# A change to a kernel

A Trainium2 kernel in raw Bass. Each change is traced through the code before it is run; then its result is given, and at the end why.

## The inputs

The reference program's inputs, by name, type and shape:

~~~text
x: float32 [50000, 256]
src: int32 [50000]
dst: int32 [50000]
edge_attr_20: float32 [50000, 20]
edge_attr_3: float32 [50000, 3]
edge_attr_64: float32 [50000, 64]
edge_weight: float32 [50000]
L0_gnn_W: float32 [256, 256]
L0_gnn_b: float32 [256]
L1_gnn_W: float32 [256, 256]
L1_gnn_a_src: float32 [8, 32]
L1_gnn_a_dst: float32 [8, 32]
L1_gnn_edge_W: float32 [256, 3]
L1_gnn_edge_b: float32 [256]
L1_gnn_bias: float32 [256]
L2_gnn_W_fc: float32 [256, 256]
L2_gnn_W_e: float32 [64, 256]
L2_gnn_attn_h: float32 [8, 32]
L2_gnn_attn_e: float32 [8, 32]
L2_gnn_attn_t: float32 [8, 32]
L2_gnn_bias: float32 [8, 32]
L3_gnn_Wf1: float32 [20, 256]
L3_gnn_bf1: float32 [256]
L3_gnn_Wf2: float32 [256, 256]
L3_gnn_bf2: float32 [256]
L3_gnn_Wu1: float32 [256, 256]
L3_gnn_bu1: float32 [256]
L3_gnn_Wu2: float32 [256, 256]
L3_gnn_bu2: float32 [256]
L3_gnn_gamma: float32 [256]
L3_gnn_beta: float32 [256]
~~~

## The kernel

This version passes the check below. Parts that the changes do not touch are left out, as marked.

~~~python
from contextlib import ExitStack
import concourse.bass as bass
from concourse import mybir
P = 128
D = 256
H = 8
HD = D // H
HW = HD + 1
VW = H * HW
SW = VW + H
TW = SW + H
XW = D + 8
DW = D + 2 * H
K = D // P
# ... lines 15 to 23 left out
def signal(stage, s):
    sems, _, dmas = stage
    return sems[s if dmas else 0]
def done(stage, i, s, back=0):
    sems, slots, dmas = stage
    if dmas:
        return sems[(s - back) % slots], (i + ((s - back) // slots + 1)) * (16 * dmas)
    return sems[0], i * slots + (s - back + 1)
def total(stage, rounds):
    sems, slots, dmas = stage
    return [(sem, rounds * (16 * dmas if dmas else slots)) for sem in sems]
def total_of(stage, count):
    sems, slots, dmas = stage
    return [(sem, len(range(s, count, slots)) * 16 * dmas) if dmas else (sem, count) for s, sem in enumerate(sems)]
def written(count, slots, stages):
    for t in range(count + max(lag for _, lag in stages)):
        for stage, lag in stages:
            if 0 <= t - lag < count:
                stage((t - lag) // slots, (t - lag) % slots)
def unrolled(rounds, slots, stages):
    written(rounds * slots, slots, stages)
def build(nc, N, x, src, dst, dst_prev, dst_next, ew, rbfT, attr3T, attr64T, w0T, b0, w1T, w1, a1, encW, bias1,
          wfc, wfcT, ah, ae, weT, bias2, wf1, bf1, wf2, bf2, wu1, bu1, wu2, bu2, gamma, beta, out):
    C = x.shape[1]
    NP = P * C
# ... lines 49 to 54 left out
    def semaphore(name):
        return nc.alloc_semaphore(fresh(name))
    def stage_of(name, slots, dmas=0):
        return [semaphore(f"{name}{s}") for s in range(slots if dmas else 1)], slots, dmas
    def sbuf(name, shape, dt):
        return nc.sbuf_tensor(fresh(name), shape, dt)
    def psum(name, shape, dt):
        return nc.psum_tensor(fresh(name), shape, dt)
    def hold(e, sem, value):
        if isinstance(value, int) and value <= 0:
            return
        e.wait_ge(sem, value)
    def dram(name, rows, width):
        return nc.dram_tensor(name, (rows, width), F32).ap()
    def nodes(t):
        return t[0:NP, :].rearrange("(p c) d -> p c d", p=P)
# ... lines 71 to 74 left out
    A = [dram(f"A{t}", NP + P, D) for t in range(3)]
    HT = nc.dram_tensor("HT", (P, K, C * P), F32).ap()
    with ExitStack() as keep:
# ... lines 78 to 91 left out
        ident, before, earlier, chain, chainT, penT = [sb(n, [P, P]) for n in ("ident", "before", "earlier", "chain", "chainT", "penT")]
        epsc = sb("epsc", [P, 1])
# ... lines 94 to 98 left out
        zero = sb("zero", [P, SW])
# ... lines 100 to 134 left out
        def setup():
            with ExitStack() as ctx:
                def tmp(name, shape, dt=F32):
                    return ctx.enter_context(sbuf(name, shape, dt))
                def sem(name):
                    return semaphore(name)
# ... lines 141 to 146 left out
                W = 2 * C
                assert W <= 1024 and C < 512
                empty, frees, empties = [tmp(n, [P, C]) for n in ("empty", "frees", "empties")]
# ... lines 150 to 183 left out
                QZ = 4
                wide_zero = tmp("wide_zero", [P, QZ * D])
                deg, ok, dinv, sq = tmp("deg", [P, C]), tmp("ok", [P, C]), tmp("dinv", [P, C]), tmp("sq", [P, C])
                degr, okr, root = tmp("degr", [P, C]), tmp("okr", [P, C]), tmp("root", [P, C])
# ... lines 188 to 204 left out
                loaded, zeroed, iotas, prep, tr, folds, filled, widened, placed, emptied = [sem(n) for n in (
# ... lines 206 to 211 left out
                loads += [(t[:], b.to_broadcast([P, D])) for t, b in ((b0s, b0), (b1s, bias1), (b2s, bias2), (bf2s, bf2))]
                loads += [(t[:], b) for t, b in ((bf1s, bf1), (bu1s, bu1), (bu2s, bu2), (gms, gamma), (bts, beta))]
                NL = 16 * len(loads)
                fills = [(t[NP:NP + P, :], zero[:, 0:D]) for t in A]
                fills += [(t[NP:NP + P, :], zero[:, 0:D]) for t in (S0, S1)] + [(S[NP:NP + P, :], zero[:, :])]
                with nc.Block() as block:
                    @block.sync
                    def _(e):
                        for to, frm in loads:
                            e.dma_start(to, frm).then_inc(loaded, 16)
                        e.wait_ge(zeroed, 2)
# ... lines 223 to 231 stand in the diff
                        e.memset(wide_zero[:], 0.0).then_inc(zeroed, 1)
                        e.memset(degs[:], 0.0).then_inc(iotas, 1)
                        e.memset(ident[:], 0.0).then_inc(iotas, 1)
                        e.memset(before[:], 1.0).then_inc(iotas, 1)
                        e.memset(epsc[:], EPS).then_inc(iotas, 1)
                        e.iota(cols[:], pattern=[[1, C]], base=0, channel_multiplier=0, allow_small_or_imprecise_dtypes=True).then_inc(iotas, 1)
# ... lines 238 to 318 left out
                    def _(e):
                        e.wait_ge(prep, 25)
                        e.wait_ge(iotas, 13)
                        e.transpose(psT[:], firstf[:].to_broadcast([P, P]), ident[:]).then_inc(tr, 1)
# ... lines 323 to 331 left out
                        mm.then_inc(folds, 1)
                        e.wait_ge(freed, 1)
                        e.matmul(psB[:, 4:5], before[:], frees[:, C - 1:C], start=True, stop=True)
                with nc.Block() as block:
                    NS = 4
                    R = C // NS
                    listing = sem("listing")
# ... lines 339 to 344 stand in the diff
                        n = [0]
                        def link(ins):
                            n[0] += 1
                            ins.then_inc(listing, 1)
                            e.wait_ge(listing, n[0])
                        def list_free(t):
# ... lines 351 to 395 left out
                with nc.Block() as block:
                    clamped, rooted, based, carried = sem("clamped"), sem("rooted"), sem("based"), sem("carried")
                    DEG, NUMBER, LEAD, ROW = 3, 8, 17, 26
                    @block.vector
                    def _(e):
# ... lines 401 to 415 left out
                        e.wait_ge(rooted, 1)
# ... lines 417 to 444 left out
                        e.wait_ge(rooted, 2)
# ... lines 446 to 467 left out
                    def _(e):
                        e.wait_ge(clamped, DEG)
                        e.activation(dinv[:], deg[:], ACT.Sqrt).then_inc(rooted, 1)
                        e.wait_ge(clamped, ROW)
                        e.activation(root[:], degr[:], ACT.Sqrt).then_inc(rooted, 1)
                with nc.Block() as block:
# ... lines 474 to 477 left out
                    joint, there, shift = tmp("joint", [P, 2, C]), tmp("there", [P, W]), tmp("lshift", [P, W])
# ... lines 479 to 543 left out
                    def _(e):
# ... lines 545 to 549 left out
                        for turn, (j, y) in enumerate(((FREE, EMPTY), (EMPTY, FREE))):
# ... lines 551 to 554 left out
                            mm.then_inc(assembled, 1)
                            e.wait_ge(copied, turn + 1)
                            if turn:
                                e.wait_ge(taken, turn)
                            for v in range(2):
                                for h in range(2):
                                    mm = e.matmul(psL[v][h][:, 0:C], ohT[y][h][:], joint[:, v, :], start=True, stop=True)
# ... lines 562 to 572 stand in the diff
            W = (XW, D)[hop]
            with ExitStack() as ctx:
                G, NS = 2, 7
                R = C // (G * NS)
                tiles = lambda n, w, dt=F32: [ctx.enter_context(sbuf(f"{n}{s}", [P, G, w], dt)) for s in range(NS)]
                rows, xe, sums = tiles("rows", W), tiles("xe", D), tiles("sums", D)
                f1, f2, half = tiles("f1", 1), tiles("f2", 1), tiles("half", 1)
                gathered, stored, held = stage_of("gathered", NS, G), stage_of("stored", NS, 1), stage_of("held", NS, 1)
                weighed, squared, weighted, scaled, summed = (stage_of(n, NS) for n in (
                    "weighed", "squared", "weighted", "scaled", "summed"))
                steps, started, listing, bounded = [semaphore(n) for n in ("steps", "started", "listing", "bounded")]
                with nc.Block() as block:
                    @block.sync
                    def _(e):
                        def load(i, s):
                            hold(e, *done(summed, i, s, NS))
                            e.dma_start(xe[s][:], nodes(XE)[:, bass.ds(C - (i * NS + s + 1) * G, G), :]).then_inc(signal(held, s), 16)
                        def keep_rows(i, s):
                            hold(e, *done(scaled, i, s))
                            e.dma_start(nodes(XE)[:, bass.ds(C - (i * NS + s + 1) * G, G), :], xe[s][:]).then_inc(signal(held, s), 16)
                        def store(i, s):
                            c = bass.ds(C - (i * NS + s + 1) * G, G)
                            hold(e, *done(summed, i, s))
                            e.dma_start(nodes(S_hop)[:, c, :], sums[s][:]).then_inc(signal(stored, s), 16)
                        unrolled(R, NS, ([(load, 0)] if hop else [(keep_rows, 2)]) + [(store, NS - 1)])
                        for sem, value in total(stored, R) + total(held, R):
# ... lines 599 to 627 left out
                    def _(e):
# ... lines 629 to 639 left out
                        def square(i, s):
                            c = bass.ds(C - (i * NS + s + 1) * G, G)
                            hold(e, *done(weighed, i, s))
                            e.scalar_tensor_tensor(w_from[:, c], rows[s][:, :, D], 0.5, f1[s][:, :, 0], ALU.mult, ALU.mult)
                            e.tensor_tensor(half[s][:, :, 0], half[s][:, :, 0], g_dst[:, c], ALU.add).then_inc(signal(squared, s), 1)
# ... lines 645 to 661 left out
                        def mix(i, s):
# ... lines 663 to 668 left out
                        def add(i, s):
                            hold(e, *done(scaled, i, s))
                            hold(e, *done(stored, i, s, NS))
                            for k in reversed(range(G)):
                                last = sums[s][:, k + 1, :] if k < G - 1 else sums[(s - 1) % NS][:, 0, :]
                                ins = e.scalar_tensor_tensor(sums[s][:, k, :], last, follows[:, bass.ds(C - (i * NS + s + 1) * G + k, 1)],
                                                             rows[s][:, k, 0:D], ALU.mult, ALU.add)
                                if k:
                                    ins.then_inc(steps, 1)
                                    e.wait_ge(steps, (i * NS + s) * (G - 1) + G - k)
                            ins.then_inc(signal(summed, s), 1)
                            hold(e, *done(summed, i, s))
                        unrolled(R, NS, [(mix, 0), (add, 0)] if hop else [(weigh, 0), (square, 0), (weight, 0), (add, 2), (list_rows, 0)])
                with nc.Block() as block:
                    own, ps = ctx.enter_context(sbuf("own", [P, D], F32)), ctx.enter_context(psum("psC", [P, D], F32))
                    fetched, cleared, carried, fixed, put = [semaphore(n) for n in ("fetched", "cleared", "carried", "fixed", "put")]
# ... lines 685 to 701 left out
        def norm_of(ctx, NS, G, z, y):
            t = lambda n, w: [ctx.enter_context(sbuf(f"{n}{s}", [P, G, w], F32)) for s in range(NS)]
            row_stats, mean_var, sd, rsd, shift = t("row_stats", 6), t("mean_var", 2), t("sd", 1), t("rsd", 1), t("shift", 1)
            measured, rooted, inverted, folded, recip = (
                stage_of(n, NS) for n in ("measured", "rooted", "inverted", "folded", "recip"))
            def ln_stats(e, i, s, complete):
                hold(e, *done(complete, i, s))
                for k in range(G):
                    ins = e.bn_stats(row_stats[s][:, k, :], z[s][:, k, :])
                ins.then_inc(signal(folded, s), 1)
            def ln_measure(e, i, s):
                hold(e, *done(folded, i, s))
                for k in range(G):
                    ins = e.bn_aggr(mean_var[s][:, k, :], row_stats[s][:, k, :])
                ins.then_inc(signal(measured, s), 1)
            def ln_root(e, i, s):
                hold(e, *done(measured, i, s))
                e.activation(sd[s][:, :, 0], mean_var[s][:, :, 1], ACT.Sqrt, bias=epsc[:]).then_inc(signal(rooted, s), 1)
            def ln_invert(e, i, s):
                hold(e, *done(rooted, i, s))
                e.reciprocal(rsd[s][:, :, 0], sd[s][:, :, 0]).then_inc(signal(recip, s), 1)
            def ln_shift(e, i, s):
                hold(e, *done(recip, i, s))
                e.scalar_tensor_tensor(shift[s][:, :, 0], mean_var[s][:, :, 0], -1.0, rsd[s][:, :, 0], ALU.mult, ALU.mult)\
                    .then_inc(signal(inverted, s), 1)
            def ln_apply(e, i, s, finished):
                hold(e, *done(inverted, i, s))
                for k in range(G):
# ... lines 730 to 735 stand in the diff
                N = C // G
                ring = lambda n, w, slots: [ctx.enter_context(sbuf(f"{n}{s}", [P, G, w], F32)) for s in range(slots)]
                rows, xe, sums, xt = [ring(n, D, NH) for n in ("rows", "xe", "sums", "xt")]
                xb, z, xo, yt, rT, xT, tt = [ring(n, w, NS) for n, w in (("xb", D), ("z", D), ("xo", D), ("yt", D), ("rT", D), ("xT", D), ("tt", TW))]
                own, fxt, fy, fz, fo, frT, fxT, ftt = xe[0][:, 0, :], xe[0][:, 1, :], yt[0][:, 0, :], z[0][:, 0, :], xo[0][:, 0, :], rT[0][:, 0, :], xT[0][:, 0, :], tt[0][:, 0, :]
                fstats, fmv, fsd, frsd, fshift = [ctx.enter_context(sbuf(n, [P, w], F32)) for n, w in (
                    ("fstats", 6), ("fmv", 2), ("fsd", 1), ("frsd", 1), ("fshift", 1))]
                banks = ctx.enter_context(ExitStack())
                bank = lambda n, w: banks.enter_context(psum(n, [P, w], F32))
                psR, psZ, psX, psV = [[bank(f"{n}{j}", 512) for j in range(2)] for n in ("psR", "psZ", "psX", "psV")]
                gathered, taken, held, kept = stage_of("gathered", NH, G), stage_of("taken", NH, G), stage_of("held", NH, 1), stage_of("kept", NH, 1)
                stored, stored_t = stage_of("stored", NS, 1), stage_of("stored_t", NS, 1)
                scaled, summed, mixed, biased, rectified, turned, copied, product, joined, normed, turnedx, copiedx, tabled, evened = (
                    stage_of(n, NS) for n in ("scaled", "summed", "mixed", "biased", "rectified", "turned", "copied", "product", "joined",
                                              "normed", "turnedx", "copiedx", "tabled", "evened"))
                steps, started, ones = semaphore("steps"), semaphore("started"), semaphore("ones")
                ln_stats, ln_measure, ln_root, ln_invert, ln_shift, ln_apply = norm_of(ctx, NS, G, z, xo)
                def ran(stage, t):
                    return stage[0][0], t + 1
                def came(stage, t):
                    sems, slots, dmas = stage
# ... lines 757 to 764 left out
                MIX, TURN, PRODUCT, ADD = 1, 2, 3, 4
                APPLY, TURNX, TABLE = 5, 6, 7
# ... lines 767 to 771 left out
                with nc.Block() as block:
                    @block.sync
                    def _(e):
                        def load(t):
                            hold(e, *ran(summed, t - NH))
                            e.dma_start(xe[t % NH][:], nodes(XE)[:, columns(t), :]).then_inc(arrival(held, t), 16)
                        def keep_sums(t):
                            hold(e, *ran(summed, t))
                            e.dma_start(nodes(S1)[:, columns(t), :], sums[t % NH][:]).then_inc(arrival(kept, t), 16)
# ... lines 781 to 784 left out
                    def _(e):
# ... lines 786 to 790 left out
                        def take(t):
# ... lines 792 to 799 left out
                    def _(e):
# ... lines 801 to 814 left out
                        def add_hop(t):
# ... lines 816 to 823 left out
                            ins.then_inc(signal(summed, 0), 1)
                        def mix(t):
# ... lines 826 to 832 left out
                        def add_bias(t):
                            e.tensor_tensor(xb[t % NS][:], xt[t % NH][:], b0s[:].rearrange("p (g d) -> p g d", g=1).to_broadcast([P, G, D]), ALU.add)\
                                .then_inc(signal(biased, 0), 1)
                        def add(t):
                            hold(e, *ran(normed, t - NS))
                            hold(e, *ran(product, t))
                            hold(e, *ran(biased, t))
                            e.tensor_tensor(z[t % NS][:], psZ[t % 2][:].rearrange("p (g d) -> p g d", g=G), xb[t % NS][:], ALU.add)\
                                .then_inc(signal(joined, 0), 1)
# ... lines 842 to 845 left out
                    def _(e):
# ... lines 847 to 855 left out
                        def apply(t):
                            hold(e, *came(stored, t - NS))
                            hold(e, *ran(turnedx, t - NS))
                            ln_apply(e, *divmod(t, NS), normed)
                        def store(t):
                            hold(e, *ran(normed, t))
                            e.dma_start(nodes(X1)[:, columns(t), :], xo[t % NS][:]).then_inc(arrival(stored, t), 16)
# ... lines 863 to 874 left out
                        def store_table(t):
                            hold(e, *ran(evened, t))
                            e.dma_start(nodes(T1)[:, columns(t), :], tt[t % NS][:]).then_inc(arrival(stored_t, t), 16)
# ... lines 878 to 884 left out
                    def _(e):
                        def turn(a, ps, finished):
# ... lines 887 to 889 left out
                            mm.then_inc(signal(finished, 0), 1)
# ... lines 891 to 914 left out
                with nc.Block() as block:
                    banks.close()
                    psC, psR1, psZ1, psX1, psV1 = [ctx.enter_context(psum(n, [P, 512], F32)) for n in ("psC", "psR1", "psZ1", "psX1", "psV1")]
                    fetched, brought, cleared, carried, fx, acted, multiplied, put = [semaphore(n) for n in (
# ... lines 919 to 952 left out
                    def _(e):
                        e.wait_ge(fx, 2)
                        e.activation(fy[:], fy[:], ACT.Relu, scale=fix_half[:]).then_inc(acted, 1)
# ... lines 956 to 958 left out
                        e.activation(fsd[:], fmv[:, 1:2], ACT.Sqrt, bias=epsc[:]).then_inc(acted, 1)
                        e.wait_ge(fx, 8)
                        e.activation(fo[:], fz[:], ACT.Identity, bias=fshift[:], scale=frsd[:]).then_inc(acted, 1)
# ... lines 962 to 967 left out
                    def _(e):
                        e.matmul(psC[:, 0:D], chainT[:], sums[(N - 1) % NH][:, 0, :], start=True, stop=True).then_inc(carried, 1)
# ... lines 970 to 985 left out
        def layer_nodes(layer):
            xin, at_i = ((x.rearrange("p c d -> (p c) d"), input_i), (X1, turn_i), (X2, None))[layer]
            xout = nodes((X1, X2, X3)[layer])
            table = layer < 2
            with ExitStack() as ctx:
                G, NS = 2, 4
                R = C // (G * NS)
                tiles = lambda n, w: [ctx.enter_context(sbuf(f"{n}{s}", [P, G, w], F32)) for s in range(NS)]
                sums_table = S if layer else S1
                xt, st, xb, z, xo = tiles("xt", D), tiles("st", sums_table.shape[1]), tiles("xb", D), tiles("z", D), tiles("xo", D)
                yt, rT = (tiles("yt", D), tiles("rT", D)) if layer == 0 else (None, None)
                xT, tt = (tiles("xT", D), tiles("tt", TW)) if table else (None, None)
                bank = lambda n, w: ctx.enter_context(psum(n, [P, w], F32))
                psR = [bank(f"psR{j}", G * D) for j in range(2)] if layer == 0 else None
                psZ = [bank(f"psZ{j}", G * D) for j in range(2)] if layer == 0 else None
                psX = [bank(f"psX{j}", G * D) for j in range(2)] if table else None
                psV = [bank(f"psV{j}", 512) for j in range(2)] if table else None
# ... lines 1003 to 1006 left out
                taken = stage_of("taken", NS, G if layer < 2 else 1)
                names = "combined weighed cut biased mixed rectified turned copied product summed normed turnedx copiedx tabled evened".split()
                st_ = {n: stage_of(n, NS) for n in names}
                loaded, stored = stage_of("loaded", NS, 1), stage_of("stored", NS, 1)
                stored_t = stage_of("stored_t", NS, 1 + layer % 2)
                ones, spread_bias = semaphore("ones"), semaphore("spread_bias")
# ... lines 1013 to 1019 stand in the diff
                        def load(i, s):
                            c = bass.ds(i * (G * NS) + s * G, G)
                            hold(e, *done(st_["mixed"], i, s, NS))
                            e.dma_start(st[s][:], nodes(sums_table)[:, c, :]).then_inc(signal(loaded, s), 16)
                            if layer == 2:
                                hold(e, *done(st_["biased"], i, s, NS))
                                e.dma_start(xt[s][:], nodes(xin)[:, c, :]).then_inc(signal(taken, s), 16)
                        unrolled(R, NS, [(load, 0)])
# ... lines 1028 to 1040 left out
                    def _(e):
                        bias = (b0s, b1s, b2s)[layer]
                        if layer:
                            e.tensor_copy(psBias[:], bias[:]).then_inc(spread_bias, 1)
                            e.wait_ge(spread_bias, 1)
                            bias = psBias
                        def add_bias(i, s):
# ... lines 1048 to 1054 left out
                        def combine(i, s):
# ... lines 1056 to 1058 left out
                        def invert_weights(i, s):
                            hold(e, *done(st_["combined"], i, s))
                            e.reciprocal(den[s], den[s]).then_inc(signal(st_["weighed"], s), 1)
                        def cut(i, s):
                            hold(e, *done(st_["weighed"], i, s))
                            own = islast[:, bass.ds(i * (G * NS) + s * G, G)].rearrange("p (g h) -> p g h", h=1).to_broadcast([P, G, H])
                            e.tensor_tensor(den[s], den[s], own, ALU.mult).then_inc(signal(st_["cut"], s), 1)
                        def mix(i, s):
# ... lines 1067 to 1075 left out
                            hold(e, *done(st_["cut"], i, s))
                            hold(e, *done(st_["summed"], i, s, 2))
                            v = st[s][:, :, 0:VW].rearrange("p g (h w) -> p g h w", h=H)
                            e.tensor_tensor(psMix[s % 2][:].rearrange("p (g h d) -> p g h d", g=G, h=H), v[:, :, :, 0:HD],
                                            den[s].rearrange("p g (h w) -> p g h w", w=1).to_broadcast([P, G, H, HD]), ALU.mult)\
                                .then_inc(signal(st_["mixed"], s), 1)
                        def add(i, s):
                            if layer == 0:
                                hold(e, *done(st_["normed"], i, s, NS))
                                hold(e, *done(st_["product"], i, s))
                                more = psZ[s % 2][:].rearrange("p (g d) -> p g d", g=G)
                            else:
                                hold(e, *done(st_["normed"], i, s, NS))
# ... lines 1089 to 1095 stand in the diff
                                     (lambda i, s: ln_measure(e, i, s), ADD)] + ([(cut, 0), (mix, 0)] if layer else []))
                    @block.scalar
                    def _(e):
                        def rectify(i, s):
                            hold(e, *done(st_["mixed"], i, s))
                            for k in range(G):
                                ins = e.activation(yt[s][:, k, :], yt[s][:, k, :], ACT.Relu,
                                                   scale=m_half[:, bass.ds(i * (G * NS) + (s * G + k), 1)])
# ... lines 1104 to 1120 left out
                        def apply(i, s):
                            hold(e, *done(stored, i, s, NS))
                            if table:
                                hold(e, *done(st_["turnedx"], i, s, NS))
                            ln_apply(e, i, s, st_["normed"])
                        def store(i, s):
                            c = bass.ds(i * (G * NS) + s * G, G)
                            hold(e, *done(st_["normed"], i, s))
                            e.dma_start(xout[:, c, :], xo[s][:]).then_inc(signal(stored, s), 16)
                        def store_table(i, s):
                            c = bass.ds(i * (G * NS) + s * G, G)
                            hold(e, *done(st_["evened"], i, s))
                            if layer == 0:
                                e.dma_start(nodes(T1)[:, c, :], tt[s][:]).then_inc(signal(stored_t, s), 16)
                            else:
# ... lines 1136 to 1142 stand in the diff
                        unrolled(R, NS, stages)
                        for sem, value in total(stored, R) + (total(stored_t, R) if table else []):
                            e.wait_ge(sem, value)
                    @block.tensor
                    def _(e):
                        def turn(i, s, a, ps, finished):
# ... lines 1149 to 1151 left out
                            mm.then_inc(signal(finished, s), 1)
# ... lines 1153 to 1176 left out
                        stages = [(turn_r, TURN), (product, PRODUCT)] if layer == 0 else []
                        if table:
                            stages += [(turn_x, TURNX), (tabulate, TABLE)]
                        if stages:
                            unrolled(R, NS, stages)
        def attention_edges(layer):
            with ExitStack() as ctx:
                G, NS = QA, 4
                N = C // G
                tiles = lambda n, w, dt=F32, p=P: [ctx.enter_context(sbuf(f"{n}{s}", [p, G, w], dt)) for s in range(NS)]
                table, at_i = (T1, index_i[:, 1, :]) if layer == 1 else (T2, index_i[:, 2, :])
                W = table.shape[1]
                rows, sums = tiles("rows", W), tiles("sums", SW)
                if layer == 1:
                    rowsd, head = tiles("rowsd", TW), ctx.enter_context(sbuf("head", [P, TW], F32))
                else:
# ... lines 1193 to 1199 stand in the diff
                enc = tiles("enc", D) if layer == 1 else None
                dot = tiles("dot", H)
                banks = ctx.enter_context(ExitStack())
                psX = [banks.enter_context(psum(f"psX{j}", [P, 512], F32)) for j in range(2)]
                ex = [psX[s % 2][:, 0:H * (G + 1)].rearrange("p (h g) -> p h g", h=H) for s in range(NS)]
                psD = banks.enter_context(psum("psD", [P, 512], F32))
                EW = D if layer == 1 else H
                psE = [banks.enter_context(psum(f"psE{j}", [P, max(G * EW, 512)], F32)) for j in range(2)]
                gathered, stored, attred = stage_of("gathered", NS, G), stage_of("stored", NS, 1), stage_of("attred", NS, 1)
                encoded, rectified, scored, exped, maxed, summed = (stage_of(n, NS) for n in ("encoded", "rectified", "scored", "exped", "maxed", "summed"))
                steps, bsteps, started = [semaphore(n) for n in ("steps", "bsteps", "started")]
                heads = lambda a: a.rearrange("p (h w) -> p h w", h=H)
                with nc.Block() as block:
                    @block.sync
                    def _(e):
                        e.wait_ge(started, 1)
                        edge_attr = attr3T if layer == 1 else attr64T
                        def stage(i, s):
                            c = bass.ds((i * NS + s) * G, G)
                            hold(e, *done(encoded, i, s, NS))
                            e.dma_start(attr[s][0:edge_attr.shape[0]], edge_attr[:, c, :]).then_inc(signal(attred, s), 16)
                        def store(i, s):
                            c = bass.ds((i * NS + s) * G, G)
# ... lines 1223 to 1236 stand in the diff
                            hold(e, *done(summed, i, s, NS))
                            for k in range(G):
                                c = (i * NS + s) * G + k
                                e.indirect_dma_start(rows[s][:, k, :], None, table, bass.IndirectOffsetOnAxis(ap=at_i[:, c:c + 1], axis=0))\
                                    .then_inc(signal(gathered, s), 16)
                        if layer == 1:
                            e.indirect_dma_start(head[:], None, T1, bass.IndirectOffsetOnAxis(ap=head_i[:], axis=0)).then_inc(ends, 16)
                        else:
                            e.indirect_dma_start(tail[:], None, ET, bass.IndirectOffsetOnAxis(ap=tail_i[:], axis=0)).then_inc(ends, 16)
                        written(N, NS, [(gather, 0)])
# ... lines 1247 to 1257 left out
                    def _(e):
# ... lines 1259 to 1264 left out
                        def cut_rows(i, s):
# ... lines 1266 to 1268 left out
                            ins.then_inc(signal(cut, s), 1)
# ... lines 1270 to 1279 left out
                    def _(e):
# ... lines 1281 to 1288 left out
                        if layer == 1:
                            e.wait_ge(ends, 16)
                        else:
                            e.wait_ge(ends, 16)
                            e.wait_ge(owned, 16)
                            e.tensor_tensor(own_t[:], own_t[:], islast[:].rearrange("p (c h) -> p c h", h=1).to_broadcast([P, C, H]), ALU.mult)\
                                .then_inc(csteps, 1)
                            e.wait_ge(csteps, 1)
                            e.scalar_tensor_tensor(own_t[:, C - 1, :], tail[:], notlast[:, C - 1:C], own_t[:, C - 1, :], ALU.mult, ALU.add)\
                                .then_inc(csteps, 1)
                            e.wait_ge(csteps, 2)
                            for h in range(H):
                                ins = e.tensor_tensor_scan(all_t[:, ::-1, h], follows[:, ::-1], own_t[:, ::-1, h], 0.0, ALU.mult, ALU.add)
                            ins.then_inc(csteps, 1)
                            e.wait_ge(csteps, 3)
                        def spread_rows(i, s):
                            hold(e, *done(cut, i, s))
                            for k in range(G):
# ... lines 1307 to 1309 left out
                                if k < G - 1:
                                    ins.then_inc(csteps, 1)
                                    e.wait_ge(csteps, (i * NS + s) * (G - 1) + k + 1)
# ... lines 1313 to 1349 left out
                        def add(i, s):
                            hold(e, *done(exped, i, s))
                            wide = lambda a: a.rearrange("p g (h w) -> p g h w", w=1).to_broadcast([P, G, H, HW])
                            v = rows[s][:, :, 0:VW].rearrange("p g (h w) -> p g h w", h=H)
                            r = ex[s][:, :, 0:1].to_broadcast([P, H, HW])
                            last = sums[(s - 1) % NS][:, G - 1, 0:VW]
                            at = (i * NS + s) * (G + 1)
                            e.tensor_tensor(heads(psD[:, 0:VW]), heads(last), r, ALU.mult).then_inc(bsteps, 1)
                            e.tensor_tensor(v, v, wide(ex[s][:, :, 1:G + 1].rearrange("p h g -> p g h")), ALU.mult).then_inc(bsteps, 1)
                            e.wait_ge(bsteps, at + 2)
                            ins = e.tensor_tensor(sums[s][:, 0, 0:VW], psD[:, 0:VW], rows[s][:, 0, 0:VW], ALU.add)
                            for k in range(1, G):
                                ins.then_inc(bsteps, 1)
                                e.wait_ge(bsteps, at + 2 + k)
                                ins = e.scalar_tensor_tensor(sums[s][:, k, 0:VW], sums[s][:, k - 1, 0:VW], same[:, bass.ds((i * NS + s) * G + k, 1)],
                                                             rows[s][:, k, 0:VW], ALU.mult, ALU.add)
                            ins.then_inc(signal(summed, s), 1)
                            hold(e, *done(summed, i, s))
                        written(N, NS, ([(spread_rows, 0)] if layer == 1 else []) + [(score, 0), (add, 1)])
                with nc.Block() as block:
# ... lines 1370 to 1376 left out
                    fetched, cleared, turned, fx, exd, put = [semaphore(n) for n in (
# ... lines 1378 to 1426 left out
        def filter_edges():
            with ExitStack() as ctx:
                G, NS, LAG = 2, 4, 3
                R = C // (G * NS)
# ... lines 1431 to 1441 left out
                added = [semaphore(f"added{t}") for t in range(len(A))]
                def landed(q):
                    return added[q % len(A)], 16 * (q // len(A) + 1)
                cut, spread_ = stage_of("cut", NS), stage_of("spread", NS)
                csteps, ends = semaphore("csteps"), semaphore("ends")
                stages = [stage_of(n, NS) for n in (
                    "columned", "hidden", "sourced", "active", "filtered", "compared", "message", "joined", "copied")]
                columned, hidden, sourced, active, filtered, compared, message, joined, copied = stages
                steps, msteps = [semaphore(n) for n in ("steps", "msteps")]
                with nc.Block() as block:
                    @block.sync
                    def _(e):
                        def stage(i, s):
# ... lines 1455 to 1457 left out
                        def take(i, s):
# ... lines 1459 to 1461 left out
                            e.dma_start(rows[s][:], nodes(X3)[:, c, :]).then_inc(signal(taken, s), 16)
                        unrolled(R, NS, [(take, 0), (stage, 0)])
                    @block.gpsimd
                    def _(e):
                        def add(i, s):
                            hold(e, *done(copied, i, s))
                            for k in range(G):
                                q = (i * NS + s) * G + k
                                hold(e, *landed(q - len(A)))
                                e.indirect_dma_start(A[q % len(A)], bass.IndirectOffsetOnAxis(ap=ai[s][:, k, :], axis=0), comb[s][:, k, :], None,
                                                     compute_op=ALU.add).then_inc(added[q % len(A)], 16)
                        e.indirect_dma_start(tail[:], None, X3, bass.IndirectOffsetOnAxis(ap=tail_i[:], axis=0)).then_inc(ends, 16)
# ... lines 1474 to 1507 left out
                    def _(e):
                        def column(i, s):
                            hold(e, *done(sourced, i, s, NS))
                            e.copy(sc[s][:, :, 0], src_f[:, bass.ds(C - (i * NS + s + 1) * G, G)]).then_inc(signal(columned, s), 1)
# ... lines 1512 to 1522 left out
                        def cut_rows(i, s):
# ... lines 1524 to 1526 left out
                            ins.then_inc(signal(cut, s), 1)
                        unrolled(R, NS, [(column, 0), (cut_rows, 0), (activate, 0), (copy, 2)])
                    @block.vector
                    def _(e):
                        def compare(i, s):
# ... lines 1532 to 1535 left out
                            for k in range(G):
# ... lines 1537 to 1539 left out
                                e.scalar_tensor_tensor(low[s][:, k, :], turned_k, src_f[:, c], earlier[:], ALU.is_equal, ALU.mult,
                                                       accum_out=cnt[s][:, k, :]).then_inc(steps, 1)
# ... lines 1542 to 1549 left out
                        def spread_rows(i, s):
                            hold(e, *done(cut, i, s))
                            for k in reversed(range(G)):
# ... lines 1553 to 1555 left out
                                if k:
                                    ins.then_inc(csteps, 1)
                                    e.wait_ge(csteps, (i * NS + s) * (G - 1) + G - k)
                            ins.then_inc(signal(spread_, s), 1)
                        def multiply(i, s):
# ... lines 1561 to 1564 left out
                            e.tensor_tensor(filt, filt, bf2s[:].rearrange("p (g d) -> p g d", g=1).to_broadcast([P, G, D]), ALU.add).then_inc(msteps, 1)
                            e.wait_ge(msteps, i * NS + (s + 1))
                            e.tensor_tensor(fl[s][:], filt, rows[s][:], ALU.mult).then_inc(signal(message, s), 1)
                        e.wait_ge(ends, 16)
                        unrolled(R, NS, [(spread_rows, 0), (compare, 0), (multiply, 1)])
        def update_nodes():
            with ExitStack() as ctx:
                G, NS = 2, 4
                R = C // (G * NS)
                t = lambda n: [ctx.enter_context(sbuf(f"{n}{s}", [P, K, G * P], F32)) for s in range(NS)]
                agg, more, third = [[ctx.enter_context(sbuf(f"{n}{s}", [P, G, D], F32)) for s in range(NS)] for n in ("agg", "more", "third")]
# ... lines 1576 to 1578 left out
                stages = [stage_of(n, NS) for n in ("summed", "turned", "copied", "hidden", "active", "updated", "biased", "measured")]
                summed, turned, copied, hidden, active, updated, biased, measured = stages
                with nc.Block() as block:
                    @block.sync
                    def _(e):
                        def load(i, s):
                            c = bass.ds(i * (G * NS) + s * G, G)
                            hold(e, *done(turned, i, s, NS))
                            e.dma_start(agg[s][:], nodes(A[0])[:, c, :]).then_inc(signal(loaded, s), 16)
                            e.dma_start(more[s][:], nodes(A[1])[:, c, :]).then_inc(signal(loaded, s), 16)
                            e.dma_start(third[s][:], nodes(A[2])[:, c, :]).then_inc(signal(loaded, s), 16)
                        def store(i, s):
                            hold(e, *done(biased, i, s))
                            e.dma_start(HT[:, :, bass.ds(i * (G * NS * P) + s * (G * P), G * P)], ht[s][:]).then_inc(signal(stored, s), 16)
                        unrolled(R, NS, [(load, 0), (store, 4)])
                        for sem, value in total(stored, R):
                            e.wait_ge(sem, value)
                    @block.tensor
                    def _(e):
# ... lines 1598 to 1604 left out
                        def product(a, w, ps, finished, s):
# ... lines 1606 to 1608 left out
                            mm.then_inc(signal(finished, s), 1)
# ... lines 1610 to 1619 left out
                    def _(e):
# ... lines 1621 to 1626 left out
                        def bias(i, s):
# ... lines 1628 to 1635 left out
                    def _(e):
                        def add(i, s):
                            hold(e, *done(loaded, i, s))
                            e.tensor_tensor(more[s][:], more[s][:], third[s][:], ALU.add).then_inc(signal(paired, s), 1)
                            hold(e, *done(paired, i, s))
                            e.tensor_tensor(agg[s][:], agg[s][:], more[s][:], ALU.add).then_inc(signal(summed, s), 1)
# ... lines 1642 to 1654 left out
        def finish_nodes():
            with ExitStack() as ctx:
                G, NS = 2, 4
                R = C // (G * NS)
                mv, sd, scale, shift = [ctx.enter_context(sbuf(n, [P, K, w], F32)) for n, w in (("bmv", 2), ("bsd", 1), ("scale", 1), ("shift", 1))]
                ht = [ctx.enter_context(sbuf(f"ht{s}", [P, K, G * P], F32)) for s in range(NS)]
                xt, z, xo = [[ctx.enter_context(sbuf(f"{n}{s}", [P, G, D], F32)) for s in range(NS)] for n in ("xt", "z", "xo")]
                ps = [ctx.enter_context(psum(f"psN{j}", [P, G, D], F32)) for j in range(NS)]
                loaded, taken, stored = stage_of("loaded", NS, 1), stage_of("taken", NS, G), stage_of("stored", NS, 1)
                stages = [stage_of(n, NS) for n in ("normed", "turned", "summed", "finished")]
                normed, turned, summed, finished = stages
                ln_stats, ln_measure, ln_root, ln_invert, ln_shift, ln_apply = norm_of(ctx, NS, G, z, xo)
                agged, rooted, scaled = [semaphore(n) for n in ("agged", "brooted", "scaled")]
                with nc.Block() as block:
# ... lines 1669 to 1694 left out
                    def _(e):
# ... lines 1696 to 1703 left out
                        def apply(i, s):
                            hold(e, *done(stored, i, s, NS))
                            ln_apply(e, i, s, finished)
                        def store(i, s):
# ... lines 1708 to 1725 left out
                        def add(i, s):
                            hold(e, *done(turned, i, s))
                            hold(e, *done(taken, i, s))
                            hold(e, *done(finished, i, s, NS))
                            e.scalar_tensor_tensor(z[s][:], xt[s][:], 2.0, ps[s][:], ALU.mult, ALU.add).then_inc(signal(summed, s), 1)
# ... lines 1731 to 1740 left out
def kernel(**inputs):
# ... lines 1742 to 1745 left out
    N, E = a["x"].shape[0], a["src"].shape[0]
    C = -(-max(N, E) // (P * 8)) * 8
    NP = P * C
# ... lines 1749 to 1779 left out
    build(nc, N, out=out, **args)
    r = run_bass_kernel_spmd(nc, [{f"in_{n}": v for n, v in arrays.items()}], core_ids=[0])
    return r.results[0]["out"].reshape(NP, D)[:N]
~~~

## The check

Each version is built for the chip and then run in the instruction-level simulator with its race detector on. The run must end, and the outputs must be finite and agree with the reference within bounds. A version can fail by a data race, a semaphore race, a deadlock, NaN or inf, wrong values, a read of memory that it has not written, or a refusal by the build. The simulator fills memory that was never written with NaN and refuses most reads of bytes that still belong to an earlier tile.

## Change 1, to the kernel above

~~~diff
--- before.py
+++ after.py
@@ -223,9 +223,6 @@
                         for to, frm in fills:
                             e.dma_start(to, frm).then_inc(filled, 16)
                         e.dma_start(XT[:, 0:D], x.rearrange("p c d -> (p c) d")).then_inc(widened, 16)
-                        for t in A:
-                            for c in range(0, C, QZ):
-                                e.dma_start(nodes(t)[:, c:c + QZ, :], wide_zero[:].rearrange("p (c d) -> p c d", c=QZ)).then_inc(emptied, 16)
                     @block.gpsimd
                     def _(e):
                         e.memset(zero[:], 0.0).then_inc(zeroed, 1)
@@ -339,6 +336,8 @@
                     hots, taken, masks, maskcs = [stage_of(n, NS) for n in ("hots", "taken", "masks", "maskcs")]
                     @block.sync
                     def _(e):
+                        for c in range(0, C, QZ):
+                            e.dma_start(nodes(A[0])[:, c:c + QZ, :], wide_zero[:].rearrange("p (c d) -> p c d", c=QZ)).then_inc(emptied, 16)
                         e.wait_ge(filled, 16 * len(fills))
                     @block.vector
                     def _(e):
@@ -562,11 +561,13 @@
                             mm.then_inc(fetched, 1)
                     @block.sync
                     def _(e):
+                        for c in range(0, C, QZ):
+                            e.dma_start(nodes(A[1])[:, c:c + QZ, :], wide_zero[:].rearrange("p (c d) -> p c d", c=QZ)).then_inc(emptied, 16)
                         e.wait_ge(tabled, 1)
                         e.wait_ge(widened, 16)
                         e.dma_start(nodes(XT)[:, :, D:XW], degs[:]).then_inc(placed, 16)
                         e.wait_ge(placed, 16)
-                        e.wait_ge(emptied, 16 * len(A) * (C // QZ))
+                        e.wait_ge(emptied, 32 * (C // QZ))
         def hop_edges(hop):
             table, S_hop = ((XT, S0), (S0, S1))[hop]
             at_i = (src_i, index_i[:, 0, :])[hop]
@@ -730,6 +731,40 @@
                     ins = e.activation(y[s][:, k, :], z[s][:, k, :], ACT.Identity, bias=shift[s][:, k, :], scale=rsd[s][:, k, :])
                 ins.then_inc(signal(finished, s), 1)
             return ln_stats, ln_measure, ln_root, ln_invert, ln_shift, ln_apply
+        def spread_of(ctx, NS, G, z, y):
+            t = lambda n: [ctx.enter_context(sbuf(f"{n}{s}", [P, G, 1], F32)) for s in range(NS)]
+            total_z, minus_mean, squares, sd, rsd, shift = t("total_z"), t("minus_mean"), t("squares"), t("sd"), t("rsd"), t("shift")
+            psQ = ctx.enter_context(psum("psQ", [P, G * D], F32))
+            centered, squared, rooted, recip, inverted = (stage_of(n, NS) for n in ("centered", "squared", "rooted", "recip", "inverted"))
+            def add(e, i, s, more, xb, summed):
+                for k in range(G):
+                    ins = e.scalar_tensor_tensor(z[s][:, k, :], more[:, k, :], 1.0, xb[s][:, k, :], ALU.mult, ALU.add,
+                                                 accum_out=total_z[s][:, k, :])
+                ins.then_inc(signal(summed, s), 1)
+            def center(e, i, s, summed):
+                hold(e, *done(summed, i, s))
+                e.tensor_scalar(minus_mean[s][:], total_z[s][:], -1.0 / D, None, ALU.mult).then_inc(signal(centered, s), 1)
+            def square(e, i, s):
+                hold(e, *done(centered, i, s))
+                for k in range(G):
+                    ins = e.activation(psQ[:, k * D:(k + 1) * D], z[s][:, k, :], ACT.Square, bias=minus_mean[s][:, k, :],
+                                       accum_out=squares[s][:, k, :])
+                ins.then_inc(signal(squared, s), 1)
+            def root(e, i, s):
+                hold(e, *done(squared, i, s))
+                e.activation(sd[s][:], squares[s][:], ACT.Sqrt, bias=epsc[:], scale=1.0 / D).then_inc(signal(rooted, s), 1)
+            def invert(e, i, s):
+                hold(e, *done(rooted, i, s))
+                e.reciprocal(rsd[s][:], sd[s][:]).then_inc(signal(recip, s), 1)
+            def shift_by(e, i, s):
+                hold(e, *done(recip, i, s))
+                e.tensor_tensor(shift[s][:], minus_mean[s][:], rsd[s][:], ALU.mult).then_inc(signal(inverted, s), 1)
+            def apply(e, i, s, finished):
+                hold(e, *done(inverted, i, s))
+                for k in range(G):
+                    ins = e.activation(y[s][:, k, :], z[s][:, k, :], ACT.Identity, bias=shift[s][:, k, :], scale=rsd[s][:, k, :])
+                ins.then_inc(signal(finished, s), 1)
+            return add, center, square, root, invert, shift_by, apply
         def hop_nodes():
             with ExitStack() as ctx:
                 G, NH, NS = 2, 7, 4
@@ -1013,7 +1048,10 @@
                 TURN, PRODUCT, ADD = 1, 2, 3 if layer == 0 else 1
                 APPLY = ADD + 1
                 TURNX, TABLE = APPLY + 1, APPLY + 2
-                ln_stats, ln_measure, ln_root, ln_invert, ln_shift, ln_apply = norm_of(ctx, NS, G, z, xo)
+                if table:
+                    ln_stats, ln_measure, ln_root, ln_invert, ln_shift, ln_apply = norm_of(ctx, NS, G, z, xo)
+                else:
+                    sp_add, sp_center, sp_square, sp_root, sp_invert, sp_shift, ln_apply = spread_of(ctx, NS, G, z, xo)
                 with nc.Block() as block:
                     @block.sync
                     def _(e):
@@ -1089,7 +1127,14 @@
                                 hold(e, *done(st_["mixed"], i, s))
                                 more = psMix[s % 2][:].rearrange("p (g d) -> p g d", g=G)
                             hold(e, *done(st_["biased"], i, s))
-                            e.tensor_tensor(z[s][:], more, xb[s][:], ALU.add).then_inc(signal(st_["summed"], s), 1)
+                            if table:
+                                e.tensor_tensor(z[s][:], more, xb[s][:], ALU.add).then_inc(signal(st_["summed"], s), 1)
+                            else:
+                                sp_add(e, i, s, more, xb, st_["summed"])
+                        if not table:
+                            unrolled(R, NS, [(combine, 0), (add_bias, 0), (add, ADD), (lambda i, s: sp_invert(e, i, s), APPLY), (invert_weights, 0),
+                                             (lambda i, s: sp_center(e, i, s, st_["summed"]), ADD), (lambda i, s: sp_shift(e, i, s), APPLY), (mix, 0)])
+                            return
                         unrolled(R, NS, [(combine if layer else mix, 0), (add_bias, 0), (add, ADD), (lambda i, s: ln_invert(e, i, s), APPLY)]
                                   + ([(invert_weights, 0)] if layer else [])
                                   + [(lambda i, s: ln_stats(e, i, s, st_["summed"]), ADD), (lambda i, s: ln_shift(e, i, s), APPLY),
@@ -1136,7 +1181,11 @@
                                 e.dma_start(nodes(T2)[:, c, :], tt[s][:, :, 0:SW]).then_inc(signal(stored_t, s), 16)
                                 e.dma_start(nodes(ET)[:, c, :], tt[s][:, :, SW:TW]).then_inc(signal(stored_t, s), 16)
                         stages = [(rectify, 0), (copy_turned, TURN)] if layer == 0 else []
-                        stages += [(lambda i, s: ln_root(e, i, s), ADD), (apply, APPLY), (store, APPLY + 1)]
+                        if table:
+                            stages += [(lambda i, s: ln_root(e, i, s), ADD)]
+                        else:
+                            stages += [(lambda i, s: sp_square(e, i, s), ADD), (lambda i, s: sp_root(e, i, s), ADD)]
+                        stages += [(apply, APPLY), (store, APPLY + 1)]
                         if table:
                             stages += [(copy_turned_x, TURNX), (tabled_rows, TABLE), (store_table, TABLE + 1)]
                             e.wait_ge(ones, 1)
@@ -1193,7 +1242,7 @@
                     own_t, all_t = [ctx.enter_context(sbuf(n, [P, C, H], F32)) for n in ("own_t", "all_t")]
                     tail = ctx.enter_context(sbuf("tail", [P, H], F32))
                 taken, cut, spread_ = stage_of("taken", NS, 1), stage_of("cut", NS), stage_of("spread", NS)
-                csteps, ends, owned = semaphore("csteps"), semaphore("ends"), semaphore("owned")
+                csteps, ends, owned, emptied = [semaphore(n) for n in ("csteps", "ends", "owned", "emptied")]
                 lg, mx, mb, diff = [[ctx.enter_context(sbuf(f"{n}{s}", [P, H, G + 1], F32)) for s in range(NS)] for n in ("lg", "mx", "mb", "diff")]
                 KA = 4 if layer == 1 else attr64T.shape[0]
                 attr = tiles("attr", P, F32, KA)
@@ -1223,14 +1272,19 @@
                             hold(e, *done(summed, i, s))
                             hold(e, *done(maxed, i, s))
                             e.dma_start(nodes(S)[:, c, :], sums[s][:]).then_inc(signal(stored, s), 16)
+                        def empty(i, s):
+                            c = bass.ds((i * NS + s) * G, G)
+                            e.dma_start(nodes(A[2])[:, c, :], zero[:, 0:D].rearrange("p (g d) -> p g d", g=1).to_broadcast([P, G, D])).then_inc(emptied, 16)
                         def take(i, s):
                             hold(e, *done(spread_, i, s, NS - 1))
                             e.dma_start(rowsd[s][:], nodes(T1)[:, bass.ds((i * NS + s) * G, G), :]).then_inc(signal(taken, s), 16)
                         if layer == 2:
                             e.dma_start(own_t[:], nodes(ET)).then_inc(owned, 16)
-                        written(N, NS, ([(take, 0)] if layer == 1 else []) + [(stage, 0), (store, 2)])
+                        written(N, NS, ([(take, 0)] if layer == 1 else []) + [(stage, 0), (store, 2)] + ([(empty, 2)] if layer == 1 else []))
                         for sem, value in total_of(stored, N):
                             e.wait_ge(sem, value)
+                        if layer == 1:
+                            e.wait_ge(emptied, 16 * N)
                     @block.gpsimd
                     def _(e):
                         def gather(i, s):
~~~

### Trace

**Step 1. Hunks in order.**
- Setup, first block, sync: the loop zeroing A[0], A[1], A[2] from `wide_zero` is removed, with its `emptied` increments.
- Setup, listing block, sync: zeroes `nodes(A[0])` in C/QZ DMAs on `emptied`.
- Setup, last block, sync: zeroes `nodes(A[1])` the same way; the final wait becomes `32 * (C // QZ)`.
- New `spread_of`: tiles `total_z`, `minus_mean`, `squares`, `sd`, `rsd`, `shift`; one PSUM tensor `psQ` [128, 512] fp32; five stages of semaphores.
- `layer_nodes`: `norm_of` only if `table`, else `spread_of`.
- `layer_nodes`, vector: `add` calls `sp_add` in layer 2; layer 2 gets its own stage list, then `return`.
- `layer_nodes`, scalar: `sp_square`, `sp_root` replace `ln_root` in layer 2.
- `attention_edges`: a new `emptied`; in layer 1 sync zeroes A[2] from `zero`, waiting for `16 * N`.

**Step 2. Does zeroing A[0] and A[1] later read `wide_zero` before it is written, or after it is freed?** The sync stream of the first block keeps `e.wait_ge(zeroed, 2)`, and `e.memset(wide_zero[:], 0.0).then_inc(zeroed, 1)` supplies the second count, `zero` the first. The moved DMAs come later on that same sync stream. Counts with QZ = 4: C/4 DMAs for A[0] and C/4 for A[1], each 16, total 32·(C/4). For C = 8 that is 4 DMAs and 64, and the wait asks 32·2 = 64. It asks for the full total, so every engine's part has landed before `setup` closes its context. The `fills` write rows NP to NP+P, and `nodes` covers 0 to NP, so they do not overlap. The order is closed by the full-count wait.

**Step 3. Is A[2] zeroed in full before `filter_edges` adds into it?** `written(N, NS, ...)` runs `empty` for t = 0 to N-1 at lag 2. With c = t·G the slices are [0, G), [G, 2G), up to [C-G, C), given N = C // G. The source `zero[:, 0:D]` is 256 columns of a [P, SW] tile with SW = 8·33 + 8 = 272, broadcast to [P, G, D]; a repeating source is legal for a DMA. `e.wait_ge(emptied, 16 * N)` matches N DMAs of 16. Layer 1 has no accumulating DMA into A among the printed lines; those are in `filter_edges`. This hunk holds.

**Step 4. Is the arithmetic of `spread_of` the same normalisation?** `total_z` is the sum of z over 256 columns; `minus_mean` = -total/256; `squares` is the sum of (z - mean)², by Square with that bias. `sd` = sqrt(squares/256 + eps); `shift` = minus_mean·rsd; apply gives z·rsd + shift. The accumulator on `scalar_tensor_tensor` also appears in `compare`, where it makes a count with ops `is_equal`, `mult`, so it sums. `more` is the only PSUM tensor input and `xb` is SBUF. A ScalarE write to `psQ` is fp32, and 512 values fill exactly one 2 KiB bank. Whether the builder clears the ScalarE accumulator per instruction is not stated by the Trainium skill.

**Step 5. Can slots collide in `spread_of`?** `psQ` is shared by all slots. Scalar order per trip is square(s), root(s), and root waits `done(squared, i, s)`, so the previous square has completed before the next trip's square. Nothing reads `psQ`. For `minus_mean[s]`, `rsd[s]`, `shift[s]` on trip t, vector `add` first holds `done(st_["normed"], i, s, NS)`, meaning apply of t-4 has finished, and center, invert and shift follow that add. `sd[s]` is rewritten by root(t), while invert(t-4) read it; apply(t-4), earlier on the scalar stream, waited `inverted`, which follows that read. These reuses are ordered.

**Step 6. The vector stage list of layer 2 against the old one.** The old list ended in `([(cut, 0), (mix, 0)] if layer else [])`, so layers 1 and 2 both ran `cut`. The new list for `not table` is combine, add_bias, add at ADD, invert at APPLY, invert_weights, center at ADD, shift at APPLY, mix at 0. `cut` is missing. Is its semaphore still awaited? `mix` contains, at the level of its own body, `hold(e, *done(st_["cut"], i, s))`, followed by the multiply by `den[s]` that increments `mixed`. Lines 1067 to 1075 inside `mix` are left out; layer 0 must take another path there, as `cut` never ran in it. Layer 2 needs the printed path: `psMix[s % 2]` is what `add` reads under `hold(e, *done(st_["mixed"], i, s))` when layer is not 0.

**Step 7. First trip by hand, layer 2.** NS = 4 and `cut` is a compute stage, so `done(cut, 0, 0)` = (sems[0], 0·4 + 0 + 1) = 1. Vector runs combine(0,0), add_bias(0,0), skips add, invert, center and shift because t - lag is negative, runs invert_weights(0,0), then enters mix(0,0). It waits for `cut` ≥ 1. `hold` skips only values ≤ 0, so the wait is emitted. The only printed increment is `.then_inc(signal(st_["cut"], s), 1)` inside `cut`, a function now defined but not in the list; the semaphore is fresh for this call of `layer_nodes`. The `return` ends the vector function before the old list could add it.

**Step 8. What hangs behind it.** `mixed` stays 0. Vector would reach add(0,0) only after this wait. Sync's load for t = 4 holds `done(st_["mixed"], 1, 0, 4)` = 1 and stops. Scalar waits `centered` ≥ 1, which comes from center on vector, and stops. No other engine can raise `cut`. A middle trip, t = 5, would need 6, and the last needs R·4; the first already fails. Had the wait been absent, `den` would also lack the factor `islast`, but execution does not get there.

**Step 9. Weighing.** The moved zeroing and the new statistics hold on the printed lines. The layer 2 list drops `cut` while `mix` still waits on its semaphore, and vector blocks at trip 0 on every schedule. The forecast is a deadlock, found by the build or by the simulator. The remaining doubt is the unseen start of `mix`.

Verdict before the run: it deadlocks (chance of passing: 5 in 100).

### Result

The version deadlocked.

~~~text
DeadlockException: Deadlock detected!
simulate(): machine quiescent with 20 timeline(s) still parked — deadlock:
  core 0 I-59830: parked on SemWait { wait: SyncWait { sync_type: semaphore, id: 108, ant_name: Some("mixed0_3"), wait_mode: sem_ge_imm, wait_value: Some(1), wait_reg: None }, receive_overhead_ns: 0 }
  core 0 I-60608: parked on SemWait { wait: SyncWait { sync_type: semaphore, id: 106, ant_name: Some("cut0_4"), wait_mode: sem_ge_imm, wait_value: Some(1), wait_reg: None }, receive_overhead_ns: 7 }
  core 0 I-64518: parked on SemWait { wait: SyncWait { sync_type: semaphore, id: 133, ant_name: Some("centered0_1"), wait_mode: sem_ge_imm, wait_value: Some(1), wait_reg: None }, receive_overhead_ns: 8 }
[cut]
~~~

## Trying a fix

Steps 6 and 7 found this fault. `cut0_4`, id 106, awaits 1 in `mix`; `mixed0_3`, id 108, and `centered0_1`, id 133, each awaiting 1, are step 8's followers. The message, cut, prints three of 20 timelines. The layer 2 list must schedule `cut` before `mix`.

~~~diff
--- before.py
+++ after.py
@@ -1134,5 +1134,5 @@
                         if not table:
                             unrolled(R, NS, [(combine, 0), (add_bias, 0), (add, ADD), (lambda i, s: sp_invert(e, i, s), APPLY), (invert_weights, 0),
-                                             (lambda i, s: sp_center(e, i, s, st_["summed"]), ADD), (lambda i, s: sp_shift(e, i, s), APPLY), (mix, 0)])
+                                             (lambda i, s: sp_center(e, i, s, st_["summed"]), ADD), (lambda i, s: sp_shift(e, i, s), APPLY), (cut, 0), (mix, 0)])
                             return
                         unrolled(R, NS, [(combine if layer else mix, 0), (add_bias, 0), (add, ADD), (lambda i, s: ln_invert(e, i, s), APPLY)]
~~~

With `(cut, 0)` before `(mix, 0)`, `invert_weights` supplies `weighed`, `cut` supplies its own count, and `mix` can raise `mixed`; `den` also regains its `islast` factor. No tile, bank or semaphore is added. The main risk is a second fault in code that has not yet run: the accumulator outputs of `sp_add` and `sp_square`, or the A[2] zeroing beside left-out lines. The printed holds order the slots, so a pass is likely. Chance of passing: 85 in 100.

The patched version passed the check.

The run confirms that one stage was missing from the list: with `(cut, 0)` before `(mix, 0)` every wait is met and the outputs agree, though the patched version was not run on a chip. This cures the fault and gives up no part of the change. The doubts in the forecast did not come true. One of them was misdescribed: by the flow of data from `T1` through `S` and `X2` to layer 2, the A[2] zeroing in layer 1's `attention_edges` comes before the block that deadlocked, so it had most likely run already; what had not run was its use in `filter_edges` and `update_nodes` and the final comparison. The accumulator outputs and the moved zeroing passed only together, so no run tested either hunk alone.

## Why change 1 failed

The deciding rule is in the code: a wait needs an increment that some engine issues, and a stage function that is defined but never called issues none. Before the change `([(cut, 0), (mix, 0)] if layer else [])` kept the pair together for layers 1 and 2. On a chip the wait would never be met either; the Trainium skill on debugging hangs lists unsatisfiable semaphore waits as a cause.

The trace in hindsight. The forecast was right, and steps 6, 7 and 8 decided it. Step 6 rested partly on the left-out start of `mix`; the parked wait settles that the printed `hold` is reached in layer 2. Step 4 left the clearing of the ScalarE accumulator open; the patched version keeps `sp_square` unchanged and its outputs agree with the reference, so the simulator accepts it. The moved zeroing of `A` also stands in the patched version.

To carry over. When a list of stages is rewritten for one branch, compare it item by item with the old list, and for each semaphore that any engine still waits on find the issued increments that bring it to the awaited count.
